# A change to a kernel

A Trainium2 kernel in raw Bass. Each change is traced through the code before it is run; then its result is given, and at the end why.

## The inputs

The reference program's inputs, by name, type and shape:

~~~text
x: float32 [16, 512, 512]
ctx_1024: float32 [16, 120, 512]
cond_1024: float32 [16, 512]
L0_xcond_Wq: float32 [512, 512]
L0_xcond_bq: float32 [512]
L0_xcond_Wkv: float32 [512, 1024]
L0_xcond_bkv: float32 [1024]
L0_xcond_Wp: float32 [512, 512]
L0_xcond_bp: float32 [512]
L0_xcond_Wss_q: float32 [512, 1024]
L0_xcond_bss_q: float32 [1024]
L0_xcond_Wss_kv: float32 [512, 1024]
L0_xcond_bss_kv: float32 [1024]
~~~

## The kernel

This version passes the check below. Parts that the changes do not touch are left out, as marked.

~~~python
import concourse.bass as bass
from concourse import mybir
from contextlib import ExitStack
def adaln_cross_attention_kernel(
    nc: bass.Bass,
    x: bass.AP,
    ctx_kv: bass.AP,
    cond: bass.AP,
    Wq: bass.AP,
    bq: bass.AP,
    Wkv: bass.AP,
    bkv: bass.AP,
# ... lines 13 to 19 left out
):
    f32, f32r = mybir.dt.float32, mybir.dt.float32r
    ALU, ACT, AX = mybir.AluOpType, mybir.ActivationFunctionType, mybir.AxisListType
    P = 128
    NB, L, D = x.shape
    KV = ctx_kv.shape[1]
    NH = 16
    DH = D // NH
    NC = D // P
    NT = L // P
    HG = P // DH
    EPS = 1e-5
    SCALE = float(DH) ** -0.5
    UNITS = NB * NC
    PAIR = 2 * NC
    GB = 4
# ... lines 36 to 41 stand in the diff
    X_AHEAD = XT_AHEAD + 2
    assert NC == NT == HG == 4 and 3 * DH == 96
    x_tiles = x.rearrange("b (t p) n -> (b t) p n", p=P)
    out_tiles = out.rearrange("b (t p) n -> (b t) p n", p=P)
    k_scratch = nc.dram_tensor("k_scratch", [NC, HG, 3 * DH, 1 + NB, KV], f32, kind="Internal").ap()[:, :, :, 1:, :]
    v_scratch = nc.dram_tensor("v_scratch", [NB, KV, D], f32, kind="Internal").ap()
    ctx = ExitStack()
    with ctx:
        def sb(name, shape, dt=f32, where=ctx):
            return where.enter_context(nc.sbuf_tensor(name, shape, dt))
        def sem(name):
            return ctx.enter_context(nc.semaphore(name))
        with ExitStack() as early:
            wss = [sb("wss_kv", [P, NC, 2 * D], f32, early), sb("wss_q", [P, NC, 2 * D], f32, early)]
# ... lines 56 to 59 left out
        stack = sb("stack", [P, 2, 2, HG, L], f32r)
        qT = sb("qT", [P, 2, 2, 2, L], f32r)
# ... lines 62 to 65 left out
        onorm = sb("onorm", [P, 2, L])
        rsum = sb("rsum", [P, L])
        xaff = sb("xaff", [P, 2, L])
        kst = sb("kst", [P, 2, HG, KV], f32r)
        kh = sb("kh", [P, 2, KV], f32r)
        kbd = sb("kbd", [P, 2, HG, KV], f32r)
        vt = sb("vt", [P, 2, D])
        bp_bc = sb("bp_bc", [P, D])
        ident = sb("ident", [P, P])
        ones = sb("ones", [P, DH])
        headmask = sb("headmask", [P, HG])
        minus_half = sb("minus_half", [P, 4])
# ... lines 78 to 84 stand in the diff
        bst = sb("bst", [P, 4, 6])
        mv = sb("mv", [P, 2, 4, 2])
        rstd = sb("rstd", [P, 2, 4])
        mneg = sb("mneg", [P, HG, NT], f32r)
        mT = sb("mT", [HG * NT, 2, P], f32r)
        def wk(hl, k):
# ... lines 91 to 125 stand in the diff
        s_store = [sem(f"s_y_stored{n}") for n in range(4)]
        s_kst = [sem("s_kst_in0"), sem("s_kst_in1")]
        s_kh = [sem("s_kh_in0"), sem("s_kh_in1")]
        s_v = [sem("s_v_in0"), sem("s_v_in1")]
        s_qst = [sem("s_qstack_in0"), sem("s_qstack_in1")]
        s_mst = [sem("s_mstack_in0"), sem("s_mstack_in1")]
        (u_qproj, u_qhi, u_qlo, u_kbd, u_smax, u_mneg, u_mt, u_mtc, u_st, u_exp, u_av, u_lnsum, u_rsum, u_rerr,
         u_onorm, u_ohi, u_olo, u_out, u_resb, u_y, u_xt, u_xaff, u_xlo) = (sem("u_" + n) for n in (
            "qproj qhi qlo kbd smax mneg mt mtcopied st exp av lnsum rsum rerr onorm outhi outlo out "
            "resbiased y xt xaff xlo").split())
# ... lines 136 to 143 stand in the diff
                self.static = isinstance(i, int)
            def has(self, d):
                return not self.static or 0 <= PAIR * self.i + self.k + d < UNITS
            def unit(self, d):
                return self.i * PAIR + (self.k + d)
            def batch(self, d):
# ... lines 150 to 152 left out
            def wait(self, eng, s, d, per=1, base=0):
                if not self.static:
                    eng.wait_ge(s, self.i * (PAIR * per) + ((self.k + d + 1) * per + base))
                    return
                n = min(PAIR * self.i + self.k + d + 1, UNITS)
                if n > 0:
                    eng.wait_ge(s, n * per + base)
            def wait_batch(self, eng, s, d, back=0):
# ... lines 161 to 166 left out
            def wait_units_of_batch(self, eng, s, d, back=0):
# ... lines 168 to 171 left out
                if n > 0:
                    eng.wait_ge(s, n)
            def wait_ring(self, eng, sems, d, dmas=1):
                m = len(sems)
                s = sems[(self.k + d) % m]
                if not self.static:
                    eng.wait_ge(s, self.i * (PAIR // m * 16 * dmas) + ((self.k + d) // m + 1) * 16 * dmas)
                    return
                n = (PAIR * self.i + self.k + d) // m + 1
                if n > 0:
                    eng.wait_ge(s, n * 16 * dmas)
            def wait_pair(self, eng, sems, d, dmas):
                m = (self.k + d) // 2
                n = PAIR // 4 * self.i + m // 2 + 1
                if not self.static or n > 0:
                    eng.wait_ge(sems[m % 2], n * (16 * dmas))
            def wait_batch_dma(self, eng, sems, d):
                bk = (self.k + d) // NC
                if not self.static:
# ... lines 191 to 198 stand in the diff
                    step(Step(i, k))
            for k in range(-1, PAIR + OUT_BEHIND):
                step(Step(NB // 2 - 1, k))
        @block.sync
        def _(sp):
            sp.dma_start(crow, cond).then_inc(s_cond, 16)
# ... lines 205 to 240 stand in the diff
                    if t.static and PAIR * t.i + t.k + d == 0:
                        sp.wait_ge(s_whi, 4)
                        sp.wait_ge(s_wlo, 4)
# ... lines 244 to 249 stand in the diff
                    sp.dma_start(vt[0:KV, par, :], v_scratch[bass.ds(t.batch(2), 1)].rearrange("a t n -> (a t) n"))\
                      .then_inc(s_v[par], 16)
                if t.has(2):
                    t.wait(sp, u_kbd, 0)
                    sp.dma_start(f(kh[:, t.k % 2, :]), k_scratch[t.chunk(2), :, 0:DH, bass.ds(t.batch(2), 1), :])\
                      .then_inc(s_kh[t.k % 2], 16)
                if t.has(1):
                    par = (t.k + 1) % 2
                    t.wait(sp, u_st, -1)
                    sp.dma_start(f(kst[0:3 * DH, par]),
                                 k_scratch[t.chunk(1), :, :, bass.ds(t.batch(1), 1), :]
                                 .rearrange("j r b n -> r j (b n)")).then_inc(s_kst[par], 16)
                q = Q_AHEAD
                if t.has(q) and (t.k + q) % 2:
                    par = ((t.k + q) // 2) % 2
                    t.wait(sp, u_qlo, q)
                    for s, hl in enumerate((HI, HI, LO)):
                        for j in range(HG):
                            sp.dma_start(f(stack[DH * s:DH * (s + 1), par, :, j, :]),
                                         f(qT[DH * j:DH * (j + 1), par, :, hl, :])).then_inc(s_qst[par], 16)
                if t.has(-OUT_BEHIND):
                    t.wait(sp, u_y, -OUT_BEHIND)
                    slot = (t.k - OUT_BEHIND) % 4
                    sp.dma_start(out_tiles[bass.ds(t.unit(-OUT_BEHIND), 1)].rearrange("a p n -> (a p) n"),
                                 xres[:, slot, :]).then_inc(s_store[slot], 16)
                if t.has(-3):
                    if not (t.static and PAIR * t.i + t.k - 3 < 4):
                        t.wait_ring(sp, s_store, -7)
# ... lines 278 to 284 stand in the diff
        def _(pool):
            gp = nc.gpsimd
            gp.memset(ident[:, :], 0.0).then_inc(s_ident, 1)
            pool.wait_ge(s_ident, 1)
            gp.affine_select(out=ident[:, :], in_=ident[:, :], compare_op=ALU.not_equal, fill=1.0, base=0,
                             pattern=[[-1, P]], channel_multiplier=1).then_inc(s_ident, 1)
            pool.wait_ge(s_ident, 2)
            gp.memset(headmask[:, :], 1.0).then_inc(s_mask, 1)
            pool.wait_ge(s_mask, 1)
            gp.affine_select(out=headmask[:, :], in_=headmask[:, :], compare_op=ALU.is_ge, fill=0.0, base=0,
                             pattern=[[-DH, HG]], channel_multiplier=1).then_inc(s_mask, 1)
            pool.wait_ge(s_mask, 2)
            gp.affine_select(out=headmask[:, :], in_=headmask[:, :], compare_op=ALU.is_ge, fill=0.0, base=DH - 1,
# ... lines 298 to 316 stand in the diff
                    t.wait_ring(pool, s_kh, 1)
                    t.wait(pool, u_smax, -1)
                    gp.tensor_tensor(kbd[:, par],
                                     f(kh[:, par, :]).rearrange("p (a n) -> p a n", a=1).broadcast_to([P, HG, KV]),
                                     headmask[:, :].rearrange("p (j a) -> p j a", a=1).broadcast_to([P, HG, KV]),
                                     ALU.mult).then_inc(u_kbd, 1)
                w = XT_AHEAD - 1
                if t.has(w):
                    par, k = ((t.k + w) // NC) % 2, t.chunk(w)
                    t.wait(pool, u_xaff, w)
                    gp.tensor_tensor(xT[:, LO, par, k, :], xaff[:, (t.k + w) % 2, :], f(xT[:, HI, par, k, :]),
                                     ALU.subtract).then_inc(u_xlo, 1)
                if t.has(-2):
                    t.wait(pool, u_ohi, -2)
                    gp.tensor_tensor(outT[:, LO, (t.k - 2) % (2 * NC), :], onorm[:, t.k % 2, :],
                                     f(outT[:, HI, (t.k - 2) % (2 * NC), :]), ALU.subtract).then_inc(u_olo, 1)
                if t.has(XT_AHEAD + 1) and t.chunk(XT_AHEAD + 1) == 0:
                    par = ((t.k + XT_AHEAD + 1) // NC) % 2
                    t.wait_batch(pool, b_aggr, XT_AHEAD + 1)
                    gp.tensor_tensor(rstd[:, par, :], mv[:, par, :, 1], eps4[:, :], ALU.add).then_inc(b_vareps, 1)
                    t.wait_batch(pool, b_vareps, XT_AHEAD + 1)
                    gp.tensor_tensor(rstd[:, par, :], rstd[:, par, :], minus_half[:, :], ALU.pow).then_inc(b_rstd, 1)
                if t.has(-5):
                    slot = (t.k - 5) % 4
                    t.wait_ring(pool, s_xres, -5)
                    gp.tensor_tensor(xres[:, slot, :], xres[:, slot, :], bp_bc[:, :], ALU.add).then_inc(u_resb, 1)
            steps(pool, step)
        @block.scalar
        def _(act):
            sc = nc.scalar
            sc.preload_act_table_set("natural_log_exp_and_others")
# ... lines 348 to 373 stand in the diff
                    t.wait_pair(act, s_qst, q - 4, 3 * HG)
                    sc.activation(qT[:, ((t.k + q) // 2) % 2, t.k % 2, HI, :], pA[:, :], ACT.Identity,
                                  bias=vecs[:, 16 + t.chunk(q):17 + t.chunk(q)]).then_inc(u_qhi, 1)
                if t.has(-1):
                    t.wait(act, u_st, -1)
                    t.wait(act, u_av, -2)
                    sc.activation(probs[0:KV, :, :], S[0:KV, :, :], ACT.Exp, scale=SCALE).then_inc(u_exp, 1)
                if t.has(-2):
                    t.wait(act, u_onorm, -2)
                    t.wait(act, u_out, -7)
                    sc.activation(outT[:, HI, (t.k - 2) % (2 * NC), :], onorm[:, t.k % 2, :], ACT.Copy)\
                      .then_inc(u_ohi, 1)
                if t.has(0):
                    t.wait(act, u_mt, 0)
                    t.wait_ring(act, s_mst, -2)
                    sc.activation(mT[:, t.k % 2, :], pA[0:HG * NT, 0:P], ACT.Copy).then_inc(u_mtc, 1)
                    t.wait(act, u_mtc, 0)
                    t.wait(act, u_st, -2)
                    act.dma_start(f(stack[3 * DH:KS, (t.k // 2) % 2, t.k % 2]), f(mT[:, t.k % 2, :]))\
                      .then_inc(s_mst[t.k % 2], 16)
                if t.has(-1):
                    t.wait(act, u_av, -1)
                    t.wait(act, u_onorm, -2)
                    sc.activation(rsum[:, :], pD[:, :], ACT.Ln).then_inc(u_lnsum, 1)
                    t.wait(act, u_lnsum, -1)
                    sc.activation(rsum[:, :], rsum[:, :], ACT.Exp, scale=-1.0).then_inc(u_rsum, 1)
                w = XT_AHEAD
                if t.has(w):
                    par, k = ((t.k + w) // NC) % 2, t.chunk(w)
                    t.wait(act, u_xt, w)
                    t.wait_batch(act, b_aff, w)
                    t.wait_units_of_batch(act, u_qproj, w, back=2)
                    t.wait(act, u_xlo, w - 2)
                    for dst in (xT[:, HI, par, k, :], xaff[:, (t.k + w) % 2, :]):
                        last = sc.activation(dst, pB[:, :], ACT.Identity, bias=affb[:, par, NC + k:NC + k + 1],
                                             scale=affb[:, par, k:k + 1])
                    last.then_inc(u_xaff, 1)
            steps(act, step)
        @block.vector
        def _(dve):
            ve = nc.vector
            ve.memset(minus_half[:, :], -0.5)
# ... lines 416 to 421 stand in the diff
            dve.wait_ge(s_cexp, 1)
            ve.tensor_scalar(cexp, cexp, 1.0, None, ALU.add).then_inc(s_cden, 1)
            dve.wait_ge(s_cden, 1)
            ve.reciprocal(cexp, cexp).then_inc(s_crec, 1)
# ... lines 426 to 510 stand in the diff
                    t.wait(dve, u_mt, -1)
                    ve.tensor_reduce(out=mneg[:, :, :].rearrange("p j t -> p t j"),
                                     in_=S[:, :, 0:HG * KV].rearrange("p t (j n) -> p t j n", j=HG),
                                     axis=AX.X, op=ALU.max, negate=True).then_inc(u_mneg, 1)
                if t.has(-2):
# ... lines 516 to 518 left out
                    ve.tensor_tensor(rsum[:, :], pD[:, :], rsum[:, :], ALU.mult).then_inc(u_rerr, 1)
# ... lines 520 to 530 left out
                if t.has(d) and t.chunk(d) == 0:
                    par = ((t.k + d) // NC) % 2
                    t.wait_batch(dve, b_rstd, d)
                    t.wait(dve, u_xt, d - 1)
                    for tt in range(NT):
                        last = ve.tensor_scalar(h[:, tt, :], xin[:, tt, :], mv[:, par, tt, 0:1],
# ... lines 537 to 539 left out
                new_batch, par = t.has(d) and t.chunk(d) == 0, ((t.k + d) // NC) % 2
                if new_batch:
                    if t.static:
                        dve.wait_ge(s_x, 16 * ((PAIR * t.i + t.k + d) // NC + 1))
                    else:
                        dve.wait_ge(s_x, t.i * 32 + 16 * ((t.k + d) // NC + 1))
                    for tt in range(NT):
                        last = ve.bn_stats(bst[:, tt, :], xin[:, tt, :])
                    last.then_inc(b_stats, 1)
# ... lines 549 to 553 left out
                    for tt in range(NT):
                        last = ve.bn_aggr(mv[:, par, tt, :], bst[:, tt, :])
                    last.then_inc(b_aggr, 1)
                if t.has(-OUT_BEHIND):
                    slot = (t.k - OUT_BEHIND) % 4
# ... lines 559 to 565 stand in the diff
            pe.wait_ge(s_ident, 2)
            pe.wait_ge(s_const, 1)
            pe.wait_ge(s_silu, 1)
            for k in range(NC):
                te.transpose(pA[:, k * NB:(k + 1) * NB], csilu[:, k * P:(k + 1) * P], ident[0:NB, 0:NB])
# ... lines 571 to 620 stand in the diff
                    t.wait(pe, u_qhi, 0)
                    t.wait(pe, u_kbd, 0)
                    t.wait(pe, u_exp, -2)
                    for tt in range(NT):
                        last = te.matmul(S[:, tt, 0:HG * KV], qT[:, (t.k // 2) % 2, par, HI, tt * P:(tt + 1) * P],
                                         kbd[:, par].rearrange("p j n -> p (j n)"), start=True, stop=True)
                    last.then_inc(u_smax, 1)
                q = Q_AHEAD
                if t.has(q):
# ... lines 630 to 635 left out
                    if t.static and t.i == 0 and t.k == -q:
                        pe.wait_ge(s_kvout, NG * (NC + GB))
                    n = 0
                    for k in range(NC):
                        for wl, xl in PASSES:
                            last = te.matmul(pA[:, :], wq[:, wl, k, c * P:(c + 1) * P], xT[:, xl, bpar, k, :],
# ... lines 642 to 644 left out
                if t.has(-1):
                    par = (t.k - 1) % 2
# ... lines 647 to 650 left out
                    for j in range(HG):
                        last = te.matmul(S[0:KV, j, :], kst[0:KS, par, j, :], stack[0:KS, ((t.k - 1) // 2) % 2, par, j, :],
                                         start=True, stop=True)
                    last.then_inc(u_st, 1)
                if t.has(-OUT_BEHIND):
# ... lines 656 to 662 left out
                    for k in range(NC):
                        for xl, wl in PASSES:
                            last = te.matmul(pB[:, :], outT[:, xl, half + k, tt * P:(tt + 1) * P], wp[:, wl, k, :],
# ... lines 666 to 675 left out
                if t.has(-1):
# ... lines 677 to 683 left out
                    for j in range(HG):
                        last = te.matmul(pD[DH * j:DH * (j + 1), :], ones[0:KV, :], probs[0:KV, j, :],
                                         start=True, stop=True)
                    last.then_inc(u_av, 1)
                w = XT_AHEAD
                if t.has(w):
                    k = t.chunk(w)
                    if k == 0:
                        t.wait_batch(pe, b_h, w)
                    t.wait(pe, u_y, -OUT_BEHIND)
                    t.wait(pe, u_xaff, w - 1)
# ... lines 695 to 701 stand in the diff
def kernel(**inputs):
    import numpy as _np
    import concourse.bacc as _bacc
    from concourse import mybir as _mybir
    from concourse.bass_utils import run_bass_kernel_spmd as _run
# ... lines 707 to 717 left out
~~~

## The check

Each version is built for the chip and then run in the instruction-level simulator with its race detector on. The run must end, and the outputs must be finite and agree with the reference within bounds. A version can fail by a data race, a semaphore race, a deadlock, NaN or inf, wrong values, a read of memory that it has not written, or a refusal by the build. The simulator fills memory that was never written with NaN and refuses most reads of bytes that still belong to an earlier tile. The race detector takes semaphore waits and drains, with what follows from them, as order. Queue order serves between TensorE's matmuls and transposes, except in the row-tile case below; on another engine it does not order a compute instruction's write after an earlier compute instruction's read, whatever the distance. It also counts as data races, when nothing orders them, two engines on one PSUM bank and 32-partition quadrant, reads included; two matmuls from different row tiles of one tiling mode into one bank and quadrant; and two Pool instructions in which different Q7 cores both read or both write the same 16 partitions, the cores being counted from each operand's start partition. A wait on an engine's compute instruction covers its earlier compute instructions. Most reads of SBUF or PSUM bytes last written under another tensor's name are refused, padding included.

## Change 1, to the kernel above

~~~diff
--- before.py
+++ after.py
@@ -36,6 +36,8 @@
     NG = NB // GB
     GN = GB * KV
     KS = 3 * DH + 1
+    CT = 32
+    TN = 2 * D * CT // P
     Q_AHEAD, XT_AHEAD, OUT_BEHIND = 2, 7, 6
     HI, LO = 0, 1
     PASSES = ((HI, HI), (HI, LO), (LO, HI))
@@ -78,7 +80,7 @@
         eps4 = sb("eps4", [P, 4])
         vecrows = sb("vecrows", [24, P])
         vecs = sb("vecs", [P, 24])
-        csT = sb("csT", [P, NC, NB])
+        csT = sb("csT", [P, NC, CT])
         aff = [sb("aff_kv", [P, 2 * NC, NB]), sb("aff_q", [P, 2 * NC, NB])]
         one_zero = sb("one_zero", [P, 2 * NC])
         affb = sb("affb", [P, 2, 2 * NC])
@@ -91,35 +93,42 @@
             return outT[:, hl, k, :]
         def wv(hl, k):
             return outT[:, hl, NC + k, :]
-        def ctxT(hl, k):
-            return stack[:, 0, hl, k, 0:GN]
+        def ctxT(g, hl, k):
+            return stack[:, g % 2, hl, k, 0:GN]
+        def kout(c, hl):
+            return qT[:, c // 2, c % 2, hl, 0:GN]
         hctx, cin = probs[0:KV], xres[0:KV]
         staging = (xin, h)
         crow, cexp = vt[0:NB, 0, :], vt[0:NB, 1, :]
         csilu, bv_bc = xaff[0:NB, 0, :], rsum
         def f(ap):
             return ap.bitcast(f32)
+        table_rows = vt[:, 1, 0:TN]
         S = ctx.enter_context(nc.psum_tensor("S", [P, 4, 512], f32))
         pA = ctx.enter_context(nc.psum_tensor("pA", [P, 512], f32))
         pB = ctx.enter_context(nc.psum_tensor("pB", [P, 512], f32))
         pV = ctx.enter_context(nc.psum_tensor("pV", [P, 512], f32))
         pD = ctx.enter_context(nc.psum_tensor("pD", [P, 512], f32))
         KVB = (pA, pB, pV, pD)
+        def vbank(g, b):
+            return KVB[b][0:KV, :] if g < NG - 1 else S[0:KV, b, :]
+        table_bank = (pB[:, 0:TN], S[:, 0, 0:TN])
+        tableT_bank = (pV[:, 0:TN], S[:, 3, 0:TN])
         s_wss = [sem("s_wss_kv_in"), sem("s_wss_q_in")]
-        s_cond, s_vecrows, s_bcast = sem("s_cond_in"), sem("s_vecrows_in"), sem("s_bcast_in")
+        s_cond, s_vecrows, s_bv, s_bp = sem("s_cond_in"), sem("s_vecrows_in"), sem("s_bv_in"), sem("s_bp_in")
         s_win = [sem(f"s_weight_in{n}") for n in range(4)]
         s_ctx = sem("s_ctx_in")
         s_const, s_ident, s_mask = sem("s_const"), sem("s_ident"), sem("s_mask")
         s_cexp, s_cden, s_crec, s_silu = sem("s_cexp"), sem("s_cden"), sem("s_crec"), sem("s_silu")
         s_early, s_earlyc = sem("s_early_transposed"), sem("s_early_copied")
-        s_ss, s_ssb, s_aff = sem("s_ss"), sem("s_ss_biased"), sem("s_aff")
+        s_ss, s_ssc, s_sst, s_ssb = sem("s_ss"), sem("s_ss_copied"), sem("s_ss_transposed"), sem("s_ss_biased")
         s_whi, s_wlo = sem("s_weight_hi"), sem("s_weight_lo")
         s_cst, s_cag, s_cve, s_crs = sem("s_ctx_stats"), sem("s_ctx_aggr"), sem("s_ctx_vareps"), sem("s_ctx_rstd")
         s_hctx = sem("s_ctx_normalised")
         s_ct, s_ctm, s_ctb, s_cthi, s_ctlo = (sem("s_ctxT"), sem("s_ctxT_scaled"), sem("s_ctxT_biased"),
                                               sem("s_ctxT_hi"), sem("s_ctxT_lo"))
         s_kv, s_kvout, s_khi = sem("s_kv_product"), sem("s_kv_evacuated"), sem("s_k_hi")
-        s_kst_out = [sem("s_k_stored0"), sem("s_k_stored1")]
+        s_kst_out = [sem(f"s_k_stored{c}") for c in range(NC)]
         s_v_out = [sem("s_v_stored0"), sem("s_v_stored1")]
         s_x = sem("s_x_in")
         s_xres = [sem(f"s_xres_in{n}") for n in range(4)]
@@ -136,8 +145,7 @@
         b_stats, b_aggr, b_vareps, b_rstd, b_h, b_aff = (sem("b_" + n) for n in
                                                          "stats aggr vareps rstd h aff".split())
         block = ctx.enter_context(nc.Block())
-        def is_first(g):
-            return isinstance(g, int) and g == 0
+        XT0 = -XT_AHEAD
         class Step:
             def __init__(self, i, k):
                 self.i, self.k = i, k
@@ -191,8 +199,8 @@
                     eng.wait_ge(sems[bk % 2], self.i * 16 + (bk // 2 + 1) * 16)
                     return
                 eng.wait_ge(sems[bk % 2], ((2 * self.i + bk) // 2 + 1) * 16)
-        def steps(eng, step):
-            for k in range(-X_AHEAD, PAIR - 1):
+        def steps(eng, step, first=-X_AHEAD):
+            for k in range(first, PAIR - 1):
                 step(Step(0, k))
             with eng.Fori(1, NB // 2 - 1) as i:
                 for k in range(-1, PAIR - 1):
@@ -205,36 +213,20 @@
             for row, src in ((0, bss_kv), (8, bss_q), (16, bq), (20, bkv[0:D])):
                 n = src.shape[0] // P
                 sp.dma_start(vecrows[row:row + n, :], src.rearrange("(a n) -> a n", n=P)).then_inc(s_vecrows, 16)
+            sp.dma_start(cin, ctx_kv[0:GB].rearrange("b t n -> t b n")).then_inc(s_ctx, 16)
             sp.dma_start(wss[0][:, :, :], Wss_kv.rearrange("(k p) n -> p k n", p=P)).then_inc(s_wss[0], 16)
-            sp.dma_start(cin, ctx_kv[0:GB].rearrange("b t n -> t b n")).then_inc(s_ctx, 16)
             weights = [Wkv[:, 0:D], Wkv[:, D:2 * D], Wq, Wp]
             for n in range(2):
                 sp.dma_start(staging[n][:, :, :], weights[n].rearrange("(k p) n -> p k n", p=P)).then_inc(s_win[n], 16)
-            sp.dma_start(wss[1][:, :, :], Wss_q.rearrange("(k p) n -> p k n", p=P)).then_inc(s_wss[1], 16)
-            sp.dma_start(bp_bc[:, :], bp.rearrange("(a n) -> a n", a=1).broadcast_to([P, D])).then_inc(s_bcast, 16)
-            sp.dma_start(bv_bc[:, :], bkv[D:2 * D].rearrange("(a n) -> a n", a=1).broadcast_to([P, D])).then_inc(s_bcast, 16)
+            sp.dma_start(bv_bc[:, :], bkv[D:2 * D].rearrange("(a n) -> a n", a=1).broadcast_to([P, D])).then_inc(s_bv, 16)
+            sp.wait_ge(s_hctx, 1)
+            sp.dma_start(cin, ctx_kv[GB:2 * GB].rearrange("b t n -> t b n")).then_inc(s_ctx, 16)
             for n in range(2, 4):
                 sp.wait_ge(s_whi, n - 1)
                 sp.wait_ge(s_wlo, n - 1)
                 sp.dma_start(staging[n - 2][:, :, :], weights[n].rearrange("(k p) n -> p k n", p=P)).then_inc(s_win[n], 16)
-            def store_group(g):
-                for c in range(NC):
-                    sp.wait_ge(s_kvout, g * (NC + GB) + (c + 1))
-                    for s, hl in enumerate((HI, LO, HI)):
-                        sp.dma_start(k_scratch[c, :, DH * s:DH * (s + 1), bass.ds(g * GB, GB), :], f(qT[:, 0, c % 2, hl, 0:GN]))\
-                          .then_inc(s_kst_out[c % 2], 16)
-                for b in range(GB):
-                    sp.wait_ge(s_kvout, g * (NC + GB) + (NC + b + 1))
-                    sp.dma_start(v_scratch[bass.ds(g * GB + b, 1)].rearrange("a t n -> (a t) n"), onorm[0:KV, b % 2, :])\
-                      .then_inc(s_v_out[b % 2], 16)
-            with sp.Fori(0, NG - 1) as g:
-                sp.wait_ge(s_hctx, g + 1)
-                sp.dma_start(cin, ctx_kv[bass.ds(g * GB + GB, GB)].rearrange("b t n -> t b n")).then_inc(s_ctx, 16)
-                store_group(g)
-            store_group(NG - 1)
-            for par in range(2):
-                sp.wait_ge(s_kst_out[par], 16 * 3 * NG * NC // 2)
-                sp.wait_ge(s_v_out[par], 16 * NG * GB // 2)
+            sp.dma_start(wss[1][:, :, :], Wss_q.rearrange("(k p) n -> p k n", p=P)).then_inc(s_wss[1], 16)
+            sp.dma_start(bp_bc[:, :], bp.rearrange("(a n) -> a n", a=1).broadcast_to([P, D])).then_inc(s_bp, 16)
             def step(t):
                 d = X_AHEAD
                 if t.chunk(d) == 0 and t.has(d):
@@ -244,6 +236,11 @@
                     t.wait_batch(sp, b_h, d, back=1)
                     sp.dma_start(xin[:, :, :], x[bass.ds(t.batch(d), 1)].rearrange("a (t p) n -> p (a t) n", p=P))\
                       .then_inc(s_x, 16)
+                if t.static and PAIR * t.i + t.k + 2 == 0:
+                    for c in range(NC):
+                        sp.wait_ge(s_kst_out[c], 16 * 3 * NG)
+                    for par in range(2):
+                        sp.wait_ge(s_v_out[par], 16 * NG * GB // 2)
                 if t.chunk(2) == 0 and t.has(2):
                     t.wait_units_of_batch(sp, u_av, 2, back=2)
                     par = ((t.k + 2) // NC) % 2
@@ -278,7 +275,23 @@
                     slot = (t.k - 3) % 4
                     sp.dma_start(xres[:, slot, :],
                                  x_tiles[bass.ds(t.unit(-3), 1)].rearrange("a p n -> (a p) n")).then_inc(s_xres[slot], 16)
-            steps(sp, step)
+            for g in range(NG):
+                if g == NG - 1:
+                    step(Step(0, -X_AHEAD))
+                for c in range(NC):
+                    sp.wait_ge(s_kvout, g * (NC + GB) + (c + 1))
+                    for s, hl in enumerate((HI, LO, HI)):
+                        sp.dma_start(k_scratch[c, :, DH * s:DH * (s + 1), g * GB:(g + 1) * GB, :], f(kout(c, hl)))\
+                          .then_inc(s_kst_out[c], 16)
+                if g + 2 < NG:
+                    sp.wait_ge(s_hctx, g + 2)
+                    sp.dma_start(cin, ctx_kv[(g + 2) * GB:(g + 3) * GB].rearrange("b t n -> t b n")).then_inc(s_ctx, 16)
+                for b in range(GB):
+                    sp.wait_ge(s_kvout, g * (NC + GB) + (NC + b + 1))
+                    sp.dma_start(v_scratch[g * GB + b], onorm[0:KV, b % 2, :]).then_inc(s_v_out[b % 2], 16)
+                    if g == NG - 1:
+                        step(Step(0, XT0 + b))
+            steps(sp, step, XT0 + GB)
             for s in s_store:
                 sp.wait_ge(s, 16 * UNITS // 4)
         @block.gpsimd
@@ -298,19 +311,16 @@
                              pattern=[[DH, HG]], channel_multiplier=-1).then_inc(s_mask, 1)
             pool.wait_ge(s_mask, 3)
             pool.wait_ge(s_const, 1)
-            pool.wait_ge(s_ssb, 1)
-            gp.tensor_scalar(aff[0][:, 0:NC, :], aff[0][:, 0:NC, :], 1.0, None, ALU.add).then_inc(s_aff, 1)
-            pool.wait_ge(s_aff, 1)
-            with pool.Fori(0, NG) as g:
+            for g in range(NG):
                 pool.wait_ge(s_cag, g + 1)
                 gp.tensor_tensor(rstd[0:KV, 0, :], mv[0:KV, 0, :, 1], eps4[0:KV, :], ALU.add).then_inc(s_cve, 1)
                 pool.wait_ge(s_cve, g + 1)
                 gp.tensor_tensor(rstd[0:KV, 0, :], rstd[0:KV, 0, :], minus_half[0:KV, :], ALU.pow).then_inc(s_crs, 1)
                 for k in range(NC):
                     pool.wait_ge(s_cthi, g * NC + (k + 1))
-                    gp.tensor_tensor(ctxT(LO, k), xaff[:, k % 2, 0:GN], f(ctxT(HI, k)), ALU.subtract)\
+                    gp.tensor_tensor(ctxT(g, LO, k), xaff[:, k % 2, 0:GN], f(ctxT(g, HI, k)), ALU.subtract)\
                       .then_inc(s_ctlo, 1)
-            pool.wait_ge(s_bcast, 32)
+            pool.wait_ge(s_bp, 16)
             def step(t):
                 if t.has(1):
                     par = (t.k + 1) % 2
@@ -348,26 +358,41 @@
             act.wait_ge(s_cond, 16)
             sc.activation(cexp, crow, ACT.Exp, scale=-1.0).then_inc(s_cexp, 1)
             weights = [outT[:, HI, 0:NC], outT[:, HI, NC:2 * NC], wq[:, HI], wp[:, HI]]
-            for n, hi in enumerate(weights):
+            def table_copy(n):
+                act.wait_ge(s_ss, n + 1)
+                sc.activation(table_rows, table_bank[n], ACT.Copy).then_inc(s_ssc, 1)
+            def weight_hi(n):
                 act.wait_ge(s_win[n], 16)
-                sc.activation(hi, staging[n % 2][:, :, :], ACT.Copy).then_inc(s_whi, 1)
-            def group(g):
+                sc.activation(weights[n], staging[n % 2][:, :, :], ACT.Copy).then_inc(s_whi, 1)
+            def ctx_hi(g):
                 for k in range(NC):
                     act.wait_ge(s_ctb, g * NC + (k + 1))
-                    if k == 0 and not is_first(g):
-                        act.wait_ge(s_kv, g * (NC + GB))
-                    sc.activation(ctxT(HI, k), xaff[:, k % 2, 0:GN], ACT.Copy).then_inc(s_cthi, 1)
+                    if k == 0 and g >= 2:
+                        act.wait_ge(s_kv, (g - 1) * (NC + GB))
+                    sc.activation(ctxT(g, HI, k), xaff[:, k % 2, 0:GN], ACT.Copy).then_inc(s_cthi, 1)
+            table_copy(0)
+            weight_hi(0)
+            ctx_hi(0)
+            weight_hi(1)
+            for g in range(NG):
                 for c in range(NC):
                     act.wait_ge(s_kv, g * (NC + GB) + (c + 1))
-                    if c >= 2 or not is_first(g):
-                        act.wait_ge(s_kst_out[c % 2], g * 96 + (c // 2) * 48)
-                    sc.activation(qT[:, 0, c % 2, HI, 0:GN], KVB[c][:, 0:GN], ACT.Identity, bias=vecs[:, 20 + c:21 + c])\
+                    if g > 0:
+                        act.wait_ge(s_kst_out[c], g * 48)
+                    sc.activation(kout(c, HI), KVB[c][:, 0:GN], ACT.Identity, bias=vecs[:, 20 + c:21 + c])\
                       .then_inc(s_khi, 1)
-            group(0)
-            with act.Fori(1, NG) as g:
-                group(g)
+                    if g == NG - 2 and c == 1:
+                        table_copy(1)
+                if g + 1 < NG:
+                    ctx_hi(g + 1)
+                if g == 0:
+                    weight_hi(2)
+                    weight_hi(3)
             def step(t):
                 q = Q_AHEAD
+                if t.static and PAIR * t.i + t.k + q == 0:
+                    for c in range(NC):
+                        act.wait_ge(s_kst_out[c], 16 * 3 * NG)
                 if t.has(q):
                     t.wait(act, u_qproj, q)
                     t.wait(act, u_smax, q - 4)
@@ -416,6 +441,7 @@
             ve.memset(eps4[:, :], EPS)
             ve.memset(one_zero[:, 0:NC], 1.0)
             ve.memset(one_zero[:, NC:2 * NC], 0.0)
+            ve.memset(csT[:, :, :], 0.0)
             for par in range(2):
                 ve.memset(f(kst[3 * DH:KS, par]), 1.0)
             ve.memset(ones[:, :], 1.0).then_inc(s_const, 1)
@@ -426,85 +452,60 @@
             dve.wait_ge(s_crec, 1)
             ve.tensor_tensor(csilu, crow, cexp, ALU.mult).then_inc(s_silu, 1)
             dve.wait_ge(s_early, 1)
-            ve.tensor_copy(csT[:, :, :], pA[:, 0:NC * NB].rearrange("p (k b) -> p k b", k=NC))
-            ve.tensor_copy(vecs[:, :], pA[:, 256:256 + 24]).then_inc(s_earlyc, 1)
+            ve.tensor_copy(csT[:, :, 0:NB], pA[:, 0:NC * NB].rearrange("p (k b) -> p k b", k=NC))
+            ve.tensor_scalar(vecs[:, 0:NC], pA[:, 256:256 + NC], 1.0, None, ALU.add)
+            ve.tensor_copy(vecs[:, NC:], pA[:, 256 + NC:256 + 24]).then_inc(s_earlyc, 1)
             lo = [outT[:, LO, 0:NC], outT[:, LO, NC:2 * NC], wq[:, LO], wp[:, LO]]
             hi = [outT[:, HI, 0:NC], outT[:, HI, NC:2 * NC], wq[:, HI], wp[:, HI]]
             def split_weight(n):
                 dve.wait_ge(s_whi, n + 1)
                 ve.tensor_tensor(lo[n], staging[n % 2][:, :, :], f(hi[n]), ALU.subtract).then_inc(s_wlo, 1)
-            split_weight(0)
-            split_weight(1)
-            dve.wait_ge(s_earlyc, 1)
-            for n in range(2):
-                dve.wait_ge(s_ss, n + 1)
-                ve.tensor_tensor(aff[n][:, :, :], (pB, pV)[n][:, 0:2 * NC * NB].rearrange("p (m b) -> p m b", b=NB),
-                                 vecs[:, 8 * n:8 * n + 8].rearrange("p (m a) -> p m a", a=1)
-                                 .broadcast_to([P, 2 * NC, NB]), ALU.add).then_inc(s_ssb, 1)
-            split_weight(2)
-            split_weight(3)
-            dve.wait_ge(s_bcast, 32)
+            def table(n):
+                dve.wait_ge(s_sst, n + 1)
+                for i in range(2):
+                    last = ve.tensor_tensor(aff[n][:, i:2 * NC:2, :],
+                                            tableT_bank[n][:, i * P:(i + 1) * P].rearrange("p (j b) -> p j b", b=CT)[:, :, 0:NB],
+                                            vecs[:, 8 * n + i:8 * n + 8:2].rearrange("p (m a) -> p m a", a=1)
+                                            .broadcast_to([P, NC, NB]), ALU.add)
+                last.then_inc(s_ssb, 1)
             def ctx_stats(g):
                 dve.wait_ge(s_ctx, g * 16 + 16)
                 for b in range(GB):
                     last = ve.bn_stats(bst[0:KV, b, :], cin[:, b, :])
                 last.then_inc(s_cst, 1)
-            def ctx_aggr():
+                dve.wait_ge(s_cst, g + 1)
                 for b in range(GB):
                     last = ve.bn_aggr(mv[0:KV, 0, b, :], bst[0:KV, b, :])
                 last.then_inc(s_cag, 1)
             def ctx_normalise(g):
                 dve.wait_ge(s_crs, g + 1)
-                if not is_first(g):
+                if g > 0:
                     dve.wait_ge(s_ct, g * NC)
                 for b in range(GB):
                     last = ve.tensor_scalar(hctx[:, b, :], cin[:, b, :], mv[0:KV, 0, b, 0:1], rstd[0:KV, 0, b:b + 1],
                                             ALU.subtract, ALU.mult)
                 last.then_inc(s_hctx, 1)
-            def ctx_scale(g):
-                for k in range(NC):
-                    dve.wait_ge(s_ct, g * NC + (k + 1))
-                    if k >= 2:
-                        dve.wait_ge(s_ctlo, g * NC + (k - 1))
-                    scale, bias = (aff[0][:, m, bass.ds(g * GB, GB)].rearrange("p (b a) -> p b a", a=1)
-                                   .broadcast_to([P, GB, KV]) for m in (k, NC + k))
-                    t3 = xaff[:, k % 2, 0:GN].rearrange("p (b t) -> p b t", b=GB)
-                    ve.tensor_tensor(t3, S[:, k, 0:GN].rearrange("p (b t) -> p b t", b=GB), scale, ALU.mult)\
-                      .then_inc(s_ctm, 1)
-                    dve.wait_ge(s_ctm, g * NC + (k + 1))
-                    ve.tensor_tensor(t3, t3, bias, ALU.add).then_inc(s_ctb, 1)
-            def k_lo(g):
-                for c in range(NC):
-                    dve.wait_ge(s_khi, g * NC + (c + 1))
-                    ve.scalar_tensor_tensor(out=qT[:, 0, c % 2, LO, 0:GN], in0=KVB[c][:, 0:GN],
-                                            scalar=vecs[:, 20 + c:21 + c], in1=f(qT[:, 0, c % 2, HI, 0:GN]),
-                                            op0=ALU.add, op1=ALU.subtract).then_inc(s_kvout, 1)
-            def v_out(g):
-                for b in range(GB):
-                    dve.wait_ge(s_kv, g * (NC + GB) + (NC + b + 1))
-                    if b >= 2 or not is_first(g):
-                        dve.wait_ge(s_v_out[b % 2], g * 32 + (b // 2) * 16)
-                    ve.tensor_tensor(onorm[0:KV, b % 2, :], KVB[b][0:KV, :], bv_bc[0:KV, :], ALU.add)\
-                      .then_inc(s_kvout, 1)
-            ctx_stats(0)
-            dve.wait_ge(s_cst, 1)
-            ctx_aggr()
-            ctx_normalise(0)
-            dve.wait_ge(s_aff, 1)
-            def group(g):
-                ctx_scale(g)
-                ctx_stats(g + 1)
-                dve.wait_ge(s_cst, g + 2)
-                k_lo(g)
-                ctx_aggr()
-                ctx_normalise(g + 1)
-                v_out(g)
-            group(0)
-            with dve.Fori(1, NG - 1) as g:
-                group(g)
-            ctx_scale(NG - 1)
-            k_lo(NG - 1)
-            v_out(NG - 1)
+            def ctx_scale(g, k):
+                n = g * NC + k
+                dve.wait_ge(s_ct, n + 1)
+                if n >= 2:
+                    dve.wait_ge(s_ctlo, n - 1)
+                scale, bias = (aff[0][:, m, g * GB:(g + 1) * GB].rearrange("p (b a) -> p b a", a=1)
+                               .broadcast_to([P, GB, KV]) for m in (k, NC + k))
+                t3 = xaff[:, k % 2, 0:GN].rearrange("p (b t) -> p b t", b=GB)
+                ve.tensor_tensor(t3, S[:, k, 0:GN].rearrange("p (b t) -> p b t", b=GB), scale, ALU.mult)\
+                  .then_inc(s_ctm, 1)
+                dve.wait_ge(s_ctm, n + 1)
+                ve.tensor_tensor(t3, t3, bias, ALU.add).then_inc(s_ctb, 1)
+            def k_lo(g, c):
+                dve.wait_ge(s_khi, g * NC + (c + 1))
+                ve.scalar_tensor_tensor(out=kout(c, LO), in0=KVB[c][:, 0:GN], scalar=vecs[:, 20 + c:21 + c],
+                                        in1=f(kout(c, HI)), op0=ALU.add, op1=ALU.subtract).then_inc(s_kvout, 1)
+            def v_out(g, b):
+                dve.wait_ge(s_kv, g * (NC + GB) + (NC + b + 1))
+                if g * GB + b >= 2:
+                    dve.wait_ge(s_v_out[b % 2], g * 32 + (b // 2) * 16)
+                ve.tensor_tensor(onorm[0:KV, b % 2, :], vbank(g, b), bv_bc[0:KV, :], ALU.add).then_inc(s_kvout, 1)
             def step(t):
                 if t.has(0):
                     t.wait(dve, u_smax, 0)
@@ -559,7 +560,47 @@
                     t.wait(dve, u_out, -OUT_BEHIND)
                     t.wait(dve, u_resb, -OUT_BEHIND)
                     ve.tensor_tensor(xres[:, slot, :], pB[:, :], xres[:, slot, :], ALU.add).then_inc(u_y, 1)
-            steps(dve, step)
+            ctx_stats(0)
+            ctx_normalise(0)
+            table(0)
+            dve.wait_ge(s_ssb, 1)
+            ctx_scale(0, 0)
+            ctx_scale(0, 1)
+            split_weight(0)
+            ctx_scale(0, 2)
+            ctx_scale(0, 3)
+            split_weight(1)
+            dve.wait_ge(s_bv, 16)
+            for g in range(NG):
+                if g + 1 < NG:
+                    if g > 0:
+                        k_lo(g, 0)
+                        k_lo(g, 1)
+                    ctx_stats(g + 1)
+                    if g == 0:
+                        k_lo(g, 0)
+                        k_lo(g, 1)
+                    k_lo(g, 2)
+                    ctx_normalise(g + 1)
+                    k_lo(g, 3)
+                    if g == NG - 2:
+                        table(1)
+                    for k in range(NC):
+                        ctx_scale(g + 1, k)
+                        v_out(g, k)
+                else:
+                    k_lo(g, 0)
+                    k_lo(g, 1)
+                    step(Step(0, XT0 - 1))
+                    k_lo(g, 2)
+                    k_lo(g, 3)
+                    for b in range(GB):
+                        step(Step(0, XT0 + b))
+                        v_out(g, b)
+                if g == 0:
+                    split_weight(2)
+                    split_weight(3)
+            steps(dve, step, XT0 + GB)
         @block.tensor
         def _(pe):
             te = nc.tensor
@@ -571,50 +612,54 @@
             pe.wait_ge(s_vecrows, 64)
             te.transpose(pA[:, 256:256 + 24], vecrows[:, :], ident[0:24, 0:24]).then_inc(s_early, 1)
             pe.wait_ge(s_earlyc, 1)
-            for n in range(2):
+            def table(n):
                 pe.wait_ge(s_wss[n], 16)
-                for m in range(2 * NC):
-                    for k in range(NC):
-                        last = te.matmul((pB, pV)[n][:, m * NB:(m + 1) * NB], wss[n][:, k, m * P:(m + 1) * P],
-                                         csT[:, k, :], start=(k == 0), stop=(k == NC - 1))
+                for k in range(NC):
+                    for j in range(P // CT):
+                        last = te.matmul(table_bank[n][CT * j:CT * (j + 1), :], csT[:, k, :],
+                                         wss[n][:, k, TN * j:TN * (j + 1)], start=(k == 0), stop=(k == NC - 1))
                 last.then_inc(s_ss, 1)
-            pe.wait_ge(s_ssb, 2)
-            def group(g):
+            def table_transposed(n):
+                pe.wait_ge(s_ssc, n + 1)
+                for i in range(TN // P):
+                    last = te.transpose(tableT_bank[n][:, i * P:(i + 1) * P], table_rows[:, i * P:(i + 1) * P], ident[:, :])
+                last.then_inc(s_sst, 1)
+            def ctx_transposed(g):
+                pe.wait_ge(s_hctx, g + 1)
                 for k in range(NC):
-                    if k == 0:
-                        pe.wait_ge(s_hctx, g + 1)
-                    if not is_first(g):
-                        pe.wait_ge(s_ctm, g * NC + k)
+                    if g > 0:
+                        pe.wait_ge(s_ctm, (g - 1) * NC + (k + 1))
+                    if g == NG - 1 and k == NC - 1:
+                        pe.wait_ge(s_ssb, 2)
                     for b in range(GB):
                         last = te.transpose(S[:, k, b * KV:(b + 1) * KV], hctx[:, b, k * P:(k + 1) * P],
                                             ident[0:KV, 0:KV])
                     last.then_inc(s_ct, 1)
-                pe.wait_ge(s_wlo, 2)
-                for c in range(NC):
-                    if not is_first(g):
-                        pe.wait_ge(s_kvout, g * (NC + GB))
-                    n = 0
-                    for k in range(NC):
-                        if c == 0:
-                            pe.wait_ge(s_ctlo, g * NC + (k + 1))
-                        for wl, xl in PASSES:
-                            last = te.matmul(KVB[c][:, 0:GN], wk(wl, k)[:, c * P:(c + 1) * P], ctxT(xl, k),
-                                             start=(n == 0), stop=(n == 3 * NC - 1))
-                            n += 1
-                    last.then_inc(s_kv, 1)
-                for b in range(GB):
-                    pe.wait_ge(s_kvout, g * (NC + GB) + (b + 1))
-                    n = 0
-                    for k in range(NC):
-                        for xl, wl in PASSES:
-                            last = te.matmul(KVB[b][0:KV, :], ctxT(xl, k)[:, b * KV:(b + 1) * KV], wv(wl, k),
-                                             start=(n == 0), stop=(n == 3 * NC - 1))
-                            n += 1
-                    last.then_inc(s_kv, 1)
-            group(0)
-            with pe.Fori(1, NG) as g:
-                group(g)
-            pe.wait_ge(s_wlo, 4)
+            def k_product(g, c):
+                if g == 0:
+                    pe.wait_ge(s_wlo, 1)
+                else:
+                    pe.wait_ge(s_kvout, (g - 1) * (NC + GB) + (NC + c + 1))
+                n = 0
+                for k in range(NC):
+                    if c == 0:
+                        pe.wait_ge(s_ctlo, g * NC + (k + 1))
+                    for wl, xl in PASSES:
+                        last = te.matmul(KVB[c][:, 0:GN], wk(wl, k)[:, c * P:(c + 1) * P], ctxT(g, xl, k),
+                                         start=(n == 0), stop=(n == 3 * NC - 1))
+                        n += 1
+                last.then_inc(s_kv, 1)
+            def v_product(g, b):
+                if g == 0:
+                    pe.wait_ge(s_wlo, 2)
+                pe.wait_ge(s_kvout, g * (NC + GB) + (b + 1))
+                n = 0
+                for k in range(NC):
+                    for xl, wl in PASSES:
+                        last = te.matmul(vbank(g, b), ctxT(g, xl, k)[:, b * KV:(b + 1) * KV], wv(wl, k),
+                                         start=(n == 0), stop=(n == 3 * NC - 1))
+                        n += 1
+                last.then_inc(s_kv, 1)
             def step(t):
                 if t.has(0):
                     par = t.k % 2
@@ -695,7 +740,26 @@
                     for tt in range(NT):
                         last = te.transpose(pB[:, tt * P:(tt + 1) * P], h[:, tt, k * P:(k + 1) * P], ident[:, :])
                     last.then_inc(u_xt, 1)
-            steps(pe, step)
+            table(0)
+            ctx_transposed(0)
+            table_transposed(0)
+            for g in range(NG):
+                for c in range(NC):
+                    k_product(g, c)
+                    if g == NG - 2 and c == 1:
+                        table(1)
+                if g == NG - 2:
+                    table_transposed(1)
+                if g + 1 < NG:
+                    ctx_transposed(g + 1)
+                for b in range(GB):
+                    v_product(g, b)
+                    if g == NG - 1:
+                        if b == 0:
+                            pe.wait_ge(s_kvout, g * (NC + GB) + NC)
+                        step(Step(0, XT0 + b))
+            pe.wait_ge(s_wlo, 4)
+            steps(pe, step, XT0 + GB)
 _INS = ["x", "ctx_1024", "cond_1024", "L0_xcond_Wq", "L0_xcond_bq", "L0_xcond_Wkv", "L0_xcond_bkv", "L0_xcond_Wp",
         "L0_xcond_bp", "L0_xcond_Wss_q", "L0_xcond_bss_q", "L0_xcond_Wss_kv", "L0_xcond_bss_kv"]
 _OUT = ((16, 512, 512), "float32")
~~~

### Trace

1. Hunks in order.
- CT=32 and TN=2*512*32/128=256 are added; csT grows to [P,4,32].
- ctxT alternates `stack[:, g % 2]`. kout gives each K chunk its own qT place. table_rows aliases vt slot 1.
- table_bank and tableT_bank use pB, pV and S banks; vbank uses the KVB banks, and S banks in the last group.
- s_bcast splits into s_bv and s_bp; s_ssc and s_sst are added; s_kst_out becomes four semaphores.
- SP: load order changes, groups are unrolled, steps -9 and -7..-4 run inside the last group, and the scratch waits move to k=-2.
- Pool: the aff add and s_aff go.
- ACT: table_copy, weight_hi and ctx_hi are interleaved; qT is guarded at k=-2.
- DVE: csT memset, +1 folded into vecs, table(n), a new group order, and early steps -8..-4.
- PE: column-tiled tables, transposes back, table(1) inside group 2, and last V products into S.

2. Does the table arithmetic hold? Stationary `csT[:, k, :]` is 128x32 and moving `wss[n][:, k, TN * j:TN * (j + 1)]` has 256 columns. Output goes to partitions 32j..32j+31. The Trainium skill's PSUM page gives zero regions per bank and quadrant, so four interleaved groups do not clear each other. Row 32j+b holds batch b, columns 256j..256j+255. Transposed block i puts that at column 32j+b, for chunk 2j+i. DVE writes `aff[n][:, i:2 * NC:2, :]`, which is 2j+i, with bias `8 * n + i:8 * n + 8:2`. The kv scale rows 0..3 gain 1 in vecs, replacing Pool's add; q keeps one_zero.

3. Is csT initialised and ordered? The memset precedes s_const. PE waits for s_const before s_early, and DVE waits for s_early before copying columns 0:16. Columns 16:32 stay zero, so table_rows is finite in all 128 partitions. vecs reaches table(0) through s_earlyc, PE and s_sst.

4. table_rows overlays cexp. The cexp read precedes s_silu, then s_early, csT and s_ss=1, which ACT awaits. The second ACT write waits for s_ss=2, from a PE instruction after the first transposes, so the earlier PE reads are covered.

5. First-table banks: pB is read by ACT before s_ssc=1, which PE awaits before k_product(0,1). pV is read by DVE before s_ssb=1; ctx_scale follows, and k_product(0,0) waits for s_ctlo 1..4. Both reads finish before PE reuses the banks.

6. Prologue progress: SP loads cin 0, wss 0, W 0 and 1, and bv. DVE stats lead to Pool s_crs=1, then s_hctx=1. PE transposes, ACT copies rows, PE transposes rows, and DVE table(0) runs. Scales 0,1 let Pool reach s_ctlo=1, so scale 2 proceeds. split_weight(1) needs s_whi=2, which ACT reaches after all four s_ctb. Nothing circular appears.

7. Group 0: cin 1 waits for s_hctx=1. DVE finishes stats 1, k_lo 0..2 and normalise 1. PE needs s_hctx=2 for ctx_transposed(1), after its K products; no DVE item before it needs a later PE item. ACT runs ctx_hi(1) after four khi. v_out(0,k) follows scale(1,k), matching PE order. W 2 and 3 need only s_whi/s_wlo 1 and 2, already reached.

8. Middle reuse at g=2: `act.wait_ge(s_kv, (g - 1) * (NC + GB))` is 8, all group-0 products, before stack[:,0] is rewritten. K place c waits for s_kst_out[c]=96, six completed DMAs. k_product(2,c) waits for 12+c+1-4... corrected: (g-1)*8+4+c+1=13+c, v_out(1,c). k_lo inherits ACT's DMA wait through s_khi. xaff at n waits for s_ctlo n-1, Pool's read of n-2. bst, mv and rstd reuse is ordered by s_crs and by the s_ct waits in the preceding scales.

9. table(1) writes S bank 0 after k_product(2,1). k_product(2,0) already waited for s_ctlo=12, so all four S reads of group 2 are over. Its transpose writes S bank 3 after s_ssc=2. ctx_transposed(3) writes bank 0 after that same wait and bank 3 after `pe.wait_ge(s_ssb, 2)`. DVE's table(1) stands before scale(3,0), so that wait is met. DVE's scale(3,3) waits for s_ct=16, which also orders aff[1] before later use.

10. Could wss_q be overwritten before table(1)? The `early` stack frees wss (32 KiB), and lines 56 to 59, left out, stand between it and `stack`. If stack lay over wss, ctx_hi(1) would destroy wss_q before group 2. The old code writes outT, wq, wp, xin and h without waiting for s_ss, so these cannot be the overlay. xT, also 32 KiB and unused in the prologue, fits; its first write follows u_xt, after table(1). The placement itself is not printed, so this remains a residual doubt.

11. Last group, PE: v_product(3,b) uses S bank b. All scales ended before k_product(3,0) finished. Step -7 writes pB after s_kvout=28, covering k_lo(3,1); v_out(2,1) was awaited by k_product(3,1). S and pA are not touched by steps before k=-2, where PE waits for s_kvout=32. s_wlo=4 precedes step -3.

12. Last group, DVE: step -8 needs s_x=16. SP issues x at the start of g=3 after s_whi=4 and s_wlo=4, reached after group 0. Step -7 needs b_rstd=1; Pool, past s_ctlo=16 and s_bp, gives it at k=-8. The DVE offsets of h and stats are partly left out, but Pool's XT_AHEAD+1 pairs with k=-8. At k=-5 SP loads batch 1 after v_out(3,2) and b_h=1. DVE needs s_x=32 at k=-4, after v_out(3,2). No cycle.

13. PE at k=-6 waits for u_xaff=1. ACT has left its group loop once s_kv=28 and serves unit 0. Pool u_xlo follows at its k=-6. xaff's old readers ended by s_ctlo=16, which PE had awaited.

14. Scratch and aliases: SP at k=-2 waits for 192 on each K semaphore and 128 on each V semaphore, before the first kh or vt load. ACT waits for the same 192 before writing qT HI; the stack writes follow u_qlo, hence s_kvout=32. v_out slots wait for g*32+(b//2)*16, e.g. 112 at (3,2), matching seven stores. rsum's bias reads end before PE's k=-2 wait. Skipped steps: PE and DVE miss -9, SP misses -8, where the printed conditions do nothing.

15. Weighing: no printed access is unordered and the counts agree. The riskiest new access is PE's late read of wss_q against stack slot 1, whose placement is unprinted; next are table(1)'s S banks, closed by s_ctlo=12 and `pe.wait_ge(s_ssb, 2)`. The forecast is a pass, with refusal of stale wss_q bytes the main alternative.

Verdict before the run: it passes the check (chance of passing: 80 in 100).

### Result

The version passed the check.

## Why change 1 passed

A near version failed with a semaphore race:

~~~text
SemaphoreRace: SP (I-71) increments semaphore 104:s_bcast_in from 16 to 32 and is not ordered after DVE (I-1918)'s wait for it >= 16, which can be met by SP (I-61) (incremented it to 16) and also by this update: on hardware the wait may pass after either.
~~~

From that version to this one:

~~~diff
--- before.py
+++ after.py
@@ -116,5 +116,5 @@
         tableT_bank = (pV[:, 0:TN], S[:, 3, 0:TN])
         s_wss = [sem("s_wss_kv_in"), sem("s_wss_q_in")]
-        s_cond, s_vecrows, s_bcast = sem("s_cond_in"), sem("s_vecrows_in"), sem("s_bcast_in")
+        s_cond, s_vecrows, s_bv, s_bp = sem("s_cond_in"), sem("s_vecrows_in"), sem("s_bv_in"), sem("s_bp_in")
         s_win = [sem(f"s_weight_in{n}") for n in range(4)]
         s_ctx = sem("s_ctx_in")
@@ -219,5 +219,5 @@
             for n in range(2):
                 sp.dma_start(staging[n][:, :, :], weights[n].rearrange("(k p) n -> p k n", p=P)).then_inc(s_win[n], 16)
-            sp.dma_start(bv_bc[:, :], bkv[D:2 * D].rearrange("(a n) -> a n", a=1).broadcast_to([P, D])).then_inc(s_bcast, 16)
+            sp.dma_start(bv_bc[:, :], bkv[D:2 * D].rearrange("(a n) -> a n", a=1).broadcast_to([P, D])).then_inc(s_bv, 16)
             sp.wait_ge(s_hctx, 1)
             sp.dma_start(cin, ctx_kv[GB:2 * GB].rearrange("b t n -> t b n")).then_inc(s_ctx, 16)
@@ -227,5 +227,5 @@
                 sp.dma_start(staging[n - 2][:, :, :], weights[n].rearrange("(k p) n -> p k n", p=P)).then_inc(s_win[n], 16)
             sp.dma_start(wss[1][:, :, :], Wss_q.rearrange("(k p) n -> p k n", p=P)).then_inc(s_wss[1], 16)
-            sp.dma_start(bp_bc[:, :], bp.rearrange("(a n) -> a n", a=1).broadcast_to([P, D])).then_inc(s_bcast, 16)
+            sp.dma_start(bp_bc[:, :], bp.rearrange("(a n) -> a n", a=1).broadcast_to([P, D])).then_inc(s_bp, 16)
             def step(t):
                 d = X_AHEAD
@@ -321,5 +321,5 @@
                     gp.tensor_tensor(ctxT(g, LO, k), xaff[:, k % 2, 0:GN], f(ctxT(g, HI, k)), ALU.subtract)\
                       .then_inc(s_ctlo, 1)
-            pool.wait_ge(s_bcast, 32)
+            pool.wait_ge(s_bp, 16)
             def step(t):
                 if t.has(1):
@@ -571,5 +571,5 @@
             ctx_scale(0, 3)
             split_weight(1)
-            dve.wait_ge(s_bcast, 16)
+            dve.wait_ge(s_bv, 16)
             for g in range(NG):
                 if g + 1 < NG:
~~~

The easiest place to break is the broadcast loads. The change puts the `bv_bc` load early and the `bp_bc` load late, and lets DVE start its V additions after only the first. The near version kept one `s_bcast` for both loads, with `dve.wait_ge(s_bcast, 16)` before the group loop. SP's (I-71) raises it from 16 to 32, and nothing orders that after DVE's wait (I-1918). The intervening SP waits, `s_hctx`, `s_whi` and `s_wlo`, do not show that the first load landed.

The deciding rule is in the message, and the DMA page agrees: engines post their +1 separately, so two DMAs in flight on one semaphore can meet a wait before the first has fully landed. `v_out` could then add stale `bv_bc` (not run on a chip).

Here `s_bv` receives only the first load and `s_bp` only the second. Each has a total of 16, so `dve.wait_ge(s_bv, 16)` and `pool.wait_ge(s_bp, 16)` each need every increment of their one DMA. The kernel before the change was safe with one semaphore because both readers waited for 32, the full total.

The trace in hindsight. The forecast was right. Step 14's list of skipped steps is incomplete: PE's first step is -7, so PE misses -8 as well as -9. Steps 8 to 12 carry most of the verdict: K product reuse at 13+c, `s_kst_out[c]` at 96, S banks behind `s_ctlo` 12 and `s_ssb` 2, and pB at `s_kvout` 28 all recount correctly. The gap is the semaphore split: step 1 only lists it, step 12 mentions `s_bp` in passing, and no step asks which DMAs could meet DVE's wait for 16. Step 10 rested on left-out lines and guessed that xT takes the freed `early` space; the pass settles that the late read of wss_q was not refused or raced, but not where xT lies. Step 12 also leaned on partly left-out DVE offsets.

To carry over. When a change makes a reader wait for only the first of two DMAs that used to be awaited together, check that no later DMA on the same semaphore can supply part of that count; a wait for the full total, or a semaphore for each load, closes it.
